# A change to a kernel

A Trainium2 kernel in raw Bass for eight cores. Each change is traced through the code before it is run; then its result is given, and at the end why.

## The inputs

From the reference program:

~~~python
kernel_name = 'mk_decoder_postln_d1_seqx_r8_95b9ea'
~~~

The reference program's inputs, by name, type and shape, before any split over the cores:

~~~text
x: float32 [16, 56, 256]
ctx_2048: float32 [16, 1500, 256]
mask_BxS2_ik0: int32 [16, 1500]
L0_attn_Wq: float32 [256, 256]
L0_attn_bq: float32 [256]
L0_attn_Wk: float32 [256, 128]
L0_attn_bk: float32 [128]
L0_attn_Wv: float32 [256, 128]
L0_attn_bv: float32 [128]
L0_attn_Wo: float32 [256, 256]
L0_attn_bo: float32 [256]
L0_attn_Wr: float32 [256, 16]
L0_attn_br: float32 [16]
L0_xattn_Wq: float32 [256, 256]
L0_xattn_bq: float32 [256]
L0_xattn_Wk: float32 [256, 256]
L0_xattn_bk: float32 [256]
L0_xattn_Wv: float32 [256, 256]
L0_xattn_bv: float32 [256]
L0_xattn_Wo: float32 [256, 256]
L0_xattn_bo: float32 [256]
L0_xattn_ln_gamma: float32 [256]
L0_xattn_ln_beta: float32 [256]
L0_xattn_residual_scale: float32 []
L0_ffn_weight_up: float32 [1024, 256]
L0_ffn_weight_down: float32 [256, 1024]
L0_ffn_norm_weight: float32 [256]
L0_ffn_gamma: float32 [256]
~~~

## The kernel

This version passes the check below. Parts that the changes do not touch are left out, as marked.

~~~python
from contextlib import ExitStack
import numpy as np
import concourse.bass as bass
from concourse import mybir
F32 = mybir.dt.float32
F32R = mybir.dt.float32r
BF16 = mybir.dt.bfloat16
I32 = mybir.dt.int32
ALU = mybir.AluOpType
ACT = mybir.ActivationFunctionType
AX = mybir.AxisListType
CORES = 8
BATCH, SEQ, D = 16, 56, 256
B = BATCH // CORES
CTX = 1500
NH, HD = 16, 16
NKV = 8
HID = 1024
SLOT = 64
KD = D // 128
HB = HID // 128
HG = 4
HN = HID // HG
CT = 125
NT = CTX // CT
NCH = 3
CH = CTX // NCH
TPC = NT // NCH
CHUNKS = B * NCH
PIECES = 2 + TPC
QUAD = 4 * SEQ
PAIR = 2 * SEQ
HQ = 2 * QUAD
RING = 4
PR = 5
CR = 3
CS = 4
WP = 4
HC = CH // 2
BEFORE = 23
LATE = (2, 2, 2, 2, 2, 1, 1, 1)
TWO_SLOTS = 10
SUMS_AT = 1
TERNARY_TILES = (3, 4, 5, 6, 7, 8, 9, 10)
FINISH_TILES = (14, 16)
LATE_ROWS_AT = 11
WARM_FIRST, WARM_OUT, WARM_NORM = 12, 3, 23
SCALE = float(HD) ** -0.5
CLIP = 50.0
EXP_MAX = float(np.exp(np.float64(CLIP)))
EXP_MIN = float(np.exp(np.float64(-CLIP)))
NEG = -1e30
MAGIC = 1.5 * 2.0 ** 23
QB = 127.0
# ... lines 55 to 57 left out
C_BV1, C_BQ2, C_BK2, C_BV2, C_BR, C_RS = 192, 194, 196, 198, 200, 201
C_HALF = 202
K_ALL = 204
W_QK, W_V, W_R, W_FIRST = 0, 384, 512, 544
def spread(ap, axis, n):
    ap = ap.unsqueeze(axis)
    shape = list(ap.shape)
    shape[axis] = n
    return ap.to_broadcast(shape)
def build(nc, x, xT, ctx_in, mask, w_first, w_o, w_q2, w_k2, w_v2, w_o2, w_up, w_down,
          rows_early, rows_late, consts, out):
    with ExitStack() as ctx:
        def sb(name, shape, dt=F32):
            return ctx.enter_context(nc.sbuf_tensor(name, shape, dt))
        def sem(name):
            return ctx.enter_context(nc.semaphore(name))
        SC = ctx.enter_context(nc.psum_tensor("SC", [128, 3, 2, 512], F32))
        A = [ctx.enter_context(nc.psum_tensor(f"A{i}", [128, 512], F32)) for i in range(2)]
        W = [SC[:, 2, i, :] for i in range(2)]
        ring = [W[0], W[1], A[0], A[1]]
        S = [SC[:, i // 2, i % 2, :] for i in range(4)]
        kc = sb("kc", [128, K_ALL])
        ident = kc[:, K_ID:K_ID + 128]
        d8 = kc[:, K_D8:K_D8 + 8]
        d2 = kc[:, C_HALF:C_HALF + 2]
        dj = kc[:, K_DJ:K_DJ + 2]
        dh = kc[0:SLOT, K_DH:K_DH + 16]
        rl = sb("rl", [128, R_LATE])
        sgam, lng_rs = (rl[:, r:r + D] for r in (R_FG, R_LNG))
        ones = sb("ones", [128, 128])
        warm_w = sb("warm_w", [128, 128], BF16)
        ones_b = sb("ones_b", [128, SLOT], BF16)
        half = sb("half", [128, 1])
        neg_half = sb("neg_half", [128, 1])
        neg_magic = sb("neg_magic", [128, 1])
        wo2 = sb("wo2", [128, KD, D])
        wk = [sb(f"wk_{s}", [128, KD, D], F32R) for s in ("hi", "lo")]
        wv = [sb(f"wv_{s}", [128, KD, D], F32R) for s in ("hi", "lo")]
# ... lines 96 to 105 left out
        rs2 = sb("rs2", [128, 1])
        mski = sb("mski", [CT, B * NT], I32)
        mscale = sb("mscale", [CT, B * NT])
        mbias = sb("mbias", [CT, B * NT])
        x1 = sb("x1", [128, D])
        x1b = sb("x1b", [128, D])
        q2 = sb("q2", [128, KD, 128])
        o2T = sb("o2T", [128, KD, 128])
        craw = sb("craw", [128, CR, 2, KD, HC])
        chi = sb("chi", [128, CS, 2, KD, HC], F32R)
        clo = sb("clo", [128, CS, 2, KD, HC], F32R)
        kst = [sb(f"kst{b}", [128, KD, CTX]) for b in range(B)]
        v2 = [sb(f"v2_{b}", [128, NT, NH // 2, 4, HD]) for b in range(B)]
        wk_raw, wv_raw = (sb(f"w{c}_raw", [128, KD * D])[:, :] for c in "kv")
        with ExitStack() as lent:
            def early(name, shape, dt=F32):
                return lent.enter_context(nc.sbuf_tensor(name, shape, dt))
# ... lines 123 to 132 left out
            qT = early("qT", [128, 2, 128])
            pe = early("pe", [128, 2 * NKV * SLOT])
            kbd = early("kbd", [128, 2, NKV * SEQ])
            vbd = early("vbd", [128, 2, NKV, 32])
            pT = early("pT", [128, NKV, 128])
            oT = rcos[:, 0:D].rearrange("p (k n) -> p k n", k=KD)
            y1 = qk[:, 0:D]
            x1T = qkr[:, 0:D].rearrange("p (k n) -> p k n", k=KD)
            er = early("er", [SLOT, SLOT])
            sg = [early(f"sg{i}", [SLOT, SEQ + 4]) for i in range(3)]
            m8 = early("m8", [SLOT, 8])
            negm = early("negm", [SLOT, SEQ], BF16)
            drop = early("drop", [SLOT, NH, SEQ], BF16)
            st_max = early("st_max", [128, NH])
            st_sum = early("st_sum", [128, NH])
            st_rec = early("st_rec", [128, NH])
            stats1 = early("stats1", [128, 6])
            mv1 = early("mv1", [128, 2])
            eps1 = early("eps1", [128, 1])
            rstd1 = early("rstd1", [128, 1])
        pe4 = pe[:, :].rearrange("p (g j k) -> p g j k", g=NKV, j=2)[:, :, :, 0:SEQ]
        pe3 = pe[:, :].rearrange("p (h k) -> p h k", k=SLOT)[:, :, 0:SEQ]
        qbd = [sb(f"qbd{b}", [128, KD, 2, SEQ]) for b in range(B)]
        P = [sb(f"P{i}", [CT, 2 * HQ]) for i in range(PR)]
        swapped = sb("swapped", [128, KD, SEQ])
        rec = sb("rec", [128, KD, SEQ])
        num = sb("num", [128, KD, SEQ])
        small = sb("small", [128, 36])
        stats2, mv2, stats3, mv3, stats4, mv4 = (
            small[:, o:o + n] for o, n in ((0, 6), (6, 2), (8, 6), (14, 2), (16, 6), (22, 2)))
        eps, eps3, rstd, rstd3, root, scale3 = (small[:, 24 + i:25 + i] for i in range(6))
        umax, least, unit, quant, s5 = (small[:, 30 + i:31 + i] for i in range(5))
        rows = craw[:, 0, :, :, :].rearrange("p h k n -> p (h k n)")
        dl, x2 = (rows[:, D * i:D * i + D] for i in range(2))
        rows_2 = craw[:, 1, :, :, :].rearrange("p h k n -> p (h k n)")
        xn, ffn, y3 = (rows_2[:, D * i:D * i + D] for i in range(3))
        th = up_raw[:, 0:HID]
        xqT = sb("xqT", [128, KD, 128], BF16)
        hT = [c[:, 0:2, :, :, :].rearrange("p c h k n -> p (c h k n)")[:, 0:HID].rearrange("p (k n) -> p k n", k=HB)
              for c in (chi, clo)]
        turned = [A[0], A[1], W[0], S[0]]
        const_in = sem("const_in")
        xT_in = sem("xT_in")
        w1_in = sem("w1_in")
        w1_rest_in = sem("w1_rest_in")
        re_in = sem("re_in")
        re_late_in = sem("re_late_in")
        x_in = sem("x_in")
        wk_in = sem("wk_in")
        wv_in = sem("wv_in")
        c0_in = [sem(f"c0_in{i}") for i in range(2)]
        c_in = [sem(f"c_in{i}") for i in range(CR)]
# ... lines 185 to 256 left out
        p2_exp = sem("p2_exp")
        p2_clip = sem("p2_clip")
        pv_done = sem("pv_done")
        den_steps = sem("den_steps")
        num_steps = sem("num_steps")
        o2_ready = sem("o2_ready")
# ... lines 263 to 281 left out
        VALUES = range(2, PIECES)
        ORDER = [(n, r) for n in range(CHUNKS) for r in (*VALUES, 0, 1)]
        RINGS = [i % RING for i in range(BEFORE)] + [(3, 0, 1)[i % 3] for i in range(len(ORDER) - BEFORE)]
        def column(p):
            r, rg = divmod(p, 4)
            return 4 * (rg % 2) + 2 * (rg // 2) + r
        def slot_of(t):
            return t % 2 if t < TWO_SLOTS else (t - TWO_SLOTS + 2) % 3
        def use_before(t):
            return max((j for j in range(t) if slot_of(j) == slot_of(t)), default=None)
        def ahead(t):
            return min(t + (2 if t < TWO_SLOTS - 2 else 3), B * NT)
        def between(t):
            return BEFORE + sum(LATE[:t]), BEFORE + sum(LATE[:t + 1])
        def chunk_in(n):
            return c_in[n % CR], 16 * (n // CR + (n % CR > 0))
        def low_count(n, h):
            return h + 1 if n == 0 else n + 2
        def bank_of(i):
            return ring[RINGS[i]]
        def last_piece(ring_bank, end):
            return max((j for j in range(end) if RINGS[j] == ring_bank), default=None)
        def k_count(i):
            return sum(r < 2 for _, r in ORDER[:i + 1])
        def v_count(i):
            return sum(r >= 2 for _, r in ORDER[:i + 1])
        def hT_group(part, g):
            n = HB // HG
            return hT[part][:, n * g:n * g + n, :].rearrange("p k n -> p (k n)")
        SUMS_NEXT = min(i for i in range(between(SUMS_AT)[1], len(ORDER)) if RINGS[i] == 3)
        def steps_with(t, tiles):
            return [step for step, tile in enumerate(tiles) if tile == t]
        def ternary_part(i, part):
            n = KD * HID // WP
            return (up_raw, down_raw)[i], slice(n * part, n * part + n)
        def at(n, r):
            return ORDER.index((n, r))
        def chunk_end(n):
            return max(at(n, r) for r in range(PIECES)) + 1
        block = ctx.enter_context(nc.Block())
        @block.sync
        def _(sp):
            def chunk(n):
                if n >= CR:
                    sp.wait_ge(clo_ready, low_count(n - CR, 1))
                sp.dma_start(craw[:, n % CR, :, :, :], ctx_in[n, :, :, :, :]).then_inc(c_in[n % CR], 16)
# ... lines 328 to 331 left out
            sp.dma_start(w1[:, :, W_QK:W_V], w_first[:, :, W_QK:W_V]).then_inc(w1_in, 16)
            sp.dma_start(kc[:, :], consts).then_inc(const_in, 16)
            sp.dma_start(re[:, R_BQK:R_BO1], rows_early[R_BQK:R_BO1].partition_broadcast(128)).then_inc(re_in, 16)
            sp.dma_start(w1[:, :, W_V:W_FIRST], w_first[:, :, W_V:W_FIRST]).then_inc(w1_rest_in, 16)
# ... lines 336 to 347 left out
            chunk(5)
            sp.dma_start(wo2[:, :, :], w_o2).then_inc(wo2_in, 16)
            sp.dma_start(rl[:, :], rows_late.partition_broadcast(128)).then_inc(rl_in, 16)
            sp.wait_ge(y3_ready, 1)
# ... lines 352 to 354 left out
        def _(te):
# ... lines 356 to 429 left out
            def masks():
                te.wait_ge(drop_ready, 1)
                for j in range(2):
                    for b in range(B):
                        rows_b = slice(32 * b, 32 * b + 32)
                        mm = te.matmul(S[j][SLOT * b:SLOT * b + SLOT, 0:NKV * SEQ], ones_b[rows_b, :],
                                       drop[rows_b, NKV * j:NKV * j + NKV, :], start=False, stop=True)
                    mm.then_inc(s1_ready, 1)
            products = ((0, 0), (1, 0), (0, 1))
            def bank_free(ring_bank, end=len(ORDER)):
                before = last_piece(ring_bank, end)
                if before is not None:
                    if ORDER[before][1] < 2:
                        te.wait_ge(k_ready, k_count(before))
                    else:
                        te.wait_ge(v_ready, v_count(before))
            def product(i, s):
                n, r = ORDER[i]
                bank = bank_of(i)
                wi, ci = products[s]
                half = (r - 2) // 2 if r >= 2 else 1
                if s == 0:
                    bank_free(RINGS[i], i)
                    if i == SUMS_NEXT:
                        te.wait_ge(w_means, 1)
                    if n == 0:
                        te.wait_ge(chi0_ready, half + 1)
                    else:
                        te.wait_ge(chi_ready, n)
                if n == 0 and r in (0, 2) and s < 2:
                    te.wait_ge((whi_ready, wlo_ready)[s], 2 - r // 2)
                if ci == 1:
                    te.wait_ge(clo_ready, low_count(n, half))
                c = (chi, clo)[ci]
                for k in range(KD):
                    first, last = s == 0 and k == 0, s == 2 and k == KD - 1
                    if r < 2:
                        mm = te.matmul(bank[:, 0:CH].rearrange("p (h n) -> p h n", h=2),
                                       wk[wi][:, k, 128 * r:128 * r + 128],
                                       c[:, n % CS, :, k, :], start=first, stop=last)
                    else:
                        at_half = CT * (r % 2)
                        mm = te.matmul(bank[0:CT, 0:D], c[:, n % CS, half, k, at_half:at_half + CT],
                                       wv[wi][:, k, :], start=first, stop=last)
                if s == 2:
                    mm.then_inc(piece_ready, 1)
            def parts(first, last, steps):
                for s in steps:
                    for i in range(first, last):
                        product(i, s)
            def pieces(first, last):
                for i in range(first, last):
                    parts(i, i + 1, range(3))
            def scores(u):
                if u < B * NT:
                    b, i = divmod(u, NT)
                    if i % TPC == 0:
                        te.wait_ge(k_ready, max(k_count(at(b * NCH + i // TPC, r)) for r in range(2)))
                    if i == 0:
                        te.wait_ge(qbd_ready, b + 1)
                    if use_before(u) is not None:
                        te.wait_ge(p2_exp, use_before(u) + 1)
                    if u == TWO_SLOTS:
                        bank_free(0)
                        bank_free(1)
                if u > 0:
                    te.wait_ge(s2_ready, u)
                for r in range(KD):
                    for rg in range(4):
                        t = u - rg // 2
                        if 0 <= t < B * NT:
                            b, i = divmod(t, NT)
                            rows_g = slice(32 * rg, 32 * rg + 32)
                            c = QUAD * (rg // 2) + PAIR * r
                            mm = te.matmul(SC[0:CT, slot_of(t), rg % 2, c:c + PAIR],
                                           kst[b][rows_g, r, CT * i:CT * i + CT], qbd[b][rows_g, r, :, :],
                                           start=rg < 2 and r == 0, stop=rg >= 2 and r == KD - 1)
                mm.then_inc(s2_ready, 1)
            def weigh(t):
                b, i = divmod(t, NT)
                te.wait_ge(p2_clip, t + 1)
                if i == 0:
                    te.wait_ge(set_den, b + 1)
                    bank_free(RING - B + b)
                if i % TPC == 0:
                    te.wait_ge(v_ready, max(v_count(at(b * NCH + i // TPC, r)) for r in range(2, PIECES)))
                for k in range(KD):
                    for e in range(2):
                        for g in range(4):
                            p = 4 * k + g
                            c = PAIR * column(p) + SEQ * e
                            mm = te.matmul(A[b][32 * g:32 * g + 32, SEQ * (2 * k + e):SEQ * (2 * k + e) + SEQ],
                                           v2[b][0:CT, i, p, 2 * e:2 * e + 2, :], P[t % PR][:, c:c + SEQ],
                                           start=i == 0 and k == e == 0, stop=i == NT - 1 and k == e == 1)
                mm.then_inc(pv_done, 1)
            def out_bias():
                te.wait_ge(rl_in, 16)
                te.wait_ge(wo2_in, 16)
                te.wait_ge(num_steps, 2)
                te.matmul(A[0][:, 0:D], ones[0:1, :], rl[0:1, R_BO2:R_BO2 + D], start=True, stop=False)
            def out_project():
                te.wait_ge(o2_ready, B)
                for k in range(KD):
                    mm = te.matmul(A[0][:, 0:D], o2T[:, k, :], wo2[:, k, :], start=False, stop=k == KD - 1)
                mm.then_inc(d3_ready, 1)
            def keep_warm(bank, n):
                for _ in range(n):
                    te.matmul(bank[:, 0:512], warm_w[:, :], spread(warm_w[:, :], 1, 4), start=True, stop=True)
            te.wait_ge(set_warm, 1)
            keep_warm(S[0], WARM_FIRST)
            parts(0, 4, range(3))
            stage1(0)
            stage1(1)
            stage1(2)
            parts(4, 6, range(3))
            stage1(3)
            parts(6, 10, range(2))
            masks()
            parts(6, 10, (2,))
            pieces(10, 12)
            parts(12, 16, range(2))
            stage1(4)
            parts(12, 16, (2,))
            stage1(5)
            pieces(16, 17)
            stage1(6)
# ... lines 556 to 561 left out
            scores(1)
            for t in range(B * NT):
                if t < len(LATE):
                    pieces(*between(t))
                for u in range(ahead(t - 1) + 1 if t else 2, ahead(t) + 1):
                    scores(u)
                weigh(t)
# ... lines 569 to 573 left out
            out_bias()
            keep_warm(SC[:, 1, 0, :], WARM_OUT)
            out_project()
            keep_warm(SC[:, 1, 0, :], WARM_NORM)
            te.wait_ge(w_ternary, 2 * WP)
            te.wait_ge(xq_ready, 1)
# ... lines 580 to 587 left out
            def turn(g):
                te.wait_ge(h_ready, g + 1)
                for k in range(HN // 128):
                    mm = te.transpose(turned[g][:, 128 * k:128 * k + 128], th[:, HN * g + 128 * k:HN * g + 128 * k + 128],
                                      ident)
                mm.then_inc(hT_ready, 1)
            def down(g, part):
                te.wait_ge((hThi_ready, hTlo_ready)[part], g + 1)
                for k in range(HB // HG * g, HB // HG * (g + 1)):
                    mm = te.matmul(W[1][:, 0:D], hT[part][:, k, :], wdn[:, k, :],
                                   start=part == 0 and k == 0, stop=part == 1 and k == HB - 1)
                return mm
            for g in range(HG - 1):
# ... lines 601 to 609 left out
        def _(se):
            def split_weights(i):
                hi, r, arrived = ((wv[0], wv_raw, wv_in), (wk[0], wk_raw, wk_in))[i]
                se.wait_ge(arrived, 16)
                se.copy(hi[:, :, :].rearrange("p k n -> p (k n)"), r).then_inc(whi_ready, 1)
            def take_piece(i):
                n, r = ORDER[i]
                b, c = divmod(n, NCH)
                bank = bank_of(i)
                se.wait_ge(piece_ready, i + 1)
                if r < 2:
                    se.activation(kst[b][:, r, CH * c:CH * c + CH], bank[:, 0:CH], ACT.Identity,
                                  bias=kc[:, C_BK2 + r:C_BK2 + r + 1]).then_inc(k_ready, 1)
                else:
                    se.copy(v2[b][0:CT, TPC * c + r - 2, :, 0:4:3, :],
                            bank[0:CT, 0:D].rearrange("p (g e d) -> p g e d", e=2, d=HD)).then_inc(v_ready, 1)
            def take_pieces(first, last):
                for i in range(first, last):
                    take_piece(i)
            def split_high(n):
                arrived, count = chunk_in(n)
                se.wait_ge(arrived, count)
                if n >= CS:
                    se.wait_ge(piece_ready, chunk_end(n - CS))
                se.copy(chi[:, n % CS, :, :, :], craw[:, n % CR, :, :, :]).then_inc(chi_ready, 1)
            def magnitudes(part):
                n = KD * HID // WP
                cols = slice(n * part, n * part + n)
                se.wait_ge(up_in, 16)
                se.activation(wup[:, :, :].rearrange("p k n -> p (k n)")[:, cols], up_raw[:, cols], ACT.Abs,
                              accum_out=wsum[:, 0, part:part + 1]).then_inc(w_abs, 1)
            def self_exponentials(j):
                se.wait_ge(s1_sub, j + 1)
                se.activation(pe4[:, :, j, :], pe4[:, :, j, :], ACT.Exp, scale=SCALE).then_inc(p1_exp, 1)
            def exponentials(t):
                se.wait_ge(s2_ready, t + 2)
                if t >= PR:
                    se.wait_ge(pv_done, t - PR + 1)
                se.activation(P[t % PR][:, :].rearrange("p (a n) -> p a n", a=2), SC[0:CT, slot_of(t), :, 0:HQ], ACT.Exp,
                              bias=mbias[:, t:t + 1], scale=mscale[:, t:t + 1]).then_inc(p2_exp, 1)
            split_weights(0)
            take_pieces(0, 4)
            se.wait_ge(set_cols, 2)
            se.wait_ge(route_ready, 1)
            se.activation(er[:, :], S[1][0:SLOT, 0:SLOT], ACT.Exp, bias=nbr[0:SLOT, :], scale=-1.0).then_inc(er_ready, 1)
            split_weights(1)
            se.wait_ge(qT_ready, 1)
            se.copy(qT[:, :, :].rearrange("p j n -> p (j n)"), S[0][:, 0:256]).then_inc(qT_copied, 1)
            split_high(1)
            take_pieces(4, 6)
            split_high(2)
            take_pieces(6, 8)
            self_exponentials(0)
            take_pieces(8, 10)
            self_exponentials(1)
            take_pieces(10, 11)
            split_high(3)
            take_pieces(11, 12)
            for part in range(2):
                magnitudes(part)
            se.wait_ge(pT_ready, 1)
            se.copy(pT[:, 0:4, :].rearrange("p g n -> p (g n)"), S[0]).then_inc(pTa_copied, 1)
            take_pieces(12, 16)
            se.wait_ge(oT_ready, 1)
            for j in range(2):
                se.activation(oT[:, j, :], S[0][:, 128 * j:128 * j + 128], ACT.Identity,
                              bias=kc[:, C_BV1 + j:C_BV1 + j + 1]).then_inc(oT_copied, 1)
            take_pieces(16, 17)
            split_high(4)
            take_pieces(17, 18)
            magnitudes(2)
            take_pieces(18, 20)
            se.wait_ge(x1T_ready, 1)
            se.copy(x1T[:, :, :].rearrange("p j n -> p (j n)"), S[2][:, 0:256]).then_inc(x1T_copied, 1)
            take_pieces(20, 22)
            se.wait_ge(q2_ready, 1)
            for r in range(KD):
                se.activation(q2[:, r, :], S[3][:, 128 * r:128 * r + 128], ACT.Identity,
                              bias=kc[:, C_BQ2 + r:C_BQ2 + r + 1]).then_inc(q2_copied, 1)
            magnitudes(3)
            take_pieces(22, BEFORE)
            se.wait_ge(set_mask, 2)
            for t in range(B * NT):
                exponentials(t)
                if t < len(LATE):
                    take_pieces(*between(t))
                if t == 1:
                    split_high(5)
            se.wait_ge(xqT_ready, 1)
            se.activation(xqT[:, 0, :], W[0][:, 0:128], ACT.Identity, bias=neg_magic[:, :]).then_inc(xqT_copied[0], 1)
            se.wait_ge(s5_ready, 1)
            for g in range(HG):
                se.wait_ge(up_ready, g + 1)
                se.activation(th[:, HN * g:HN * g + HN], S[g][:, 0:HN], ACT.Tanh, scale=s5).then_inc(tanh_ready, 1)
            for g in range(HG):
                se.wait_ge(hT_ready, g + 1)
                se.copy(hT_group(0, g), turned[g][:, 0:HN]).then_inc(hThi_ready, 1)
            se.wait_ge(y3_ready, 1)
            se.dma_start(out[1, :, :], y3[SLOT:SLOT + SEQ, :]).then_inc(y_out, 16)
        @block.gpsimd
        def _(ge):
            ge.memset(ones[:, :], 1.0).then_inc(set_ones, 1)
            ge.memset(ones_b[:, :], 1.0).then_inc(set_ones, 1)
            ge.memset(neg_half[:, :], -0.5).then_inc(set_ones, 1)
            ge.memset(neg_magic[:, :], -MAGIC).then_inc(set_ones, 1)
            ge.memset(half[:, :], 0.5).then_inc(set_ones, 1)
            ge.memset(v2[0][:, :, :, 1:3, :], 1.0).then_inc(set_den, 1)
            ge.wait_ge(x_in, 16)
            ge.wait_ge(re_late_in, 16)
            ge.wait_ge(s1_sub, 2)
            ge.tensor_tensor(xb[:, :], xt[:, :], re[:, R_BO1:R_BO1 + D], ALU.add).then_inc(xb_ready, 1)
            ge.wait_ge(set_ones, 3)
            ge.wait_ge(y1_eps, 1)
            ge.tensor_tensor(rstd1[:, :], eps1[:, :], neg_half[:, :], ALU.pow).then_inc(y1_rstd, 1)
            ge.wait_ge(qbd_ready, 2)
            ge.memset(v2[1][:, :, :, 1:3, :], 1.0).then_inc(set_den, 1)
            for o, of, power, s in ((rstd, eps, neg_half, 1), (root, eps, half, 2), (scale3, eps, neg_half, 2),
                                    (rstd3, eps3, neg_half, 3), (rstd, eps, neg_half, 4)):
# ... lines 728 to 730 left out
        def _(ve):
            heads = "p (h d) -> p h d"
            def first_high(h):
                ve.wait_ge(c0_in[h], 16)
                ve.tensor_copy(chi[:, 0, h, :, :], craw[:, 0, h, :, :]).then_inc(chi0_ready, 1)
            def first_low(h):
                ve.wait_ge(chi0_ready, h + 1)
                ve.tensor_tensor(clo[:, 0, h, :, :], craw[:, 0, h, :, :], chi[:, 0, h, :, :].bitcast(F32),
                                 ALU.subtract).then_inc(clo_ready, 1)
            def split_low(n):
                ve.wait_ge(chi_ready, n)
                if n >= CS:
                    ve.wait_ge(piece_ready, chunk_end(n - CS))
                ve.tensor_tensor(clo[:, n % CS, :, :, :], craw[:, n % CR, :, :, :],
                                 chi[:, n % CS, :, :, :].bitcast(F32), ALU.subtract).then_inc(clo_ready, 1)
            def weights_low(i):
                hi, lo, r = ((wv[0], wv[1], wv_raw), (wk[0], wk[1], wk_raw))[i]
                ve.wait_ge(whi_ready, i + 1)
                ve.tensor_tensor(lo[:, :, :].rearrange("p k n -> p (k n)"), r,
                                 hi[:, :, :].rearrange("p k n -> p (k n)").bitcast(F32), ALU.subtract)\
                  .then_inc(wlo_ready, 1)
            def down_magnitudes(part):
                ve.wait_ge(down_in, 16)
                _, cols = ternary_part(1, part)
                ve.tensor_reduce(wsum[:, 1, part:part + 1], down_raw[:, cols], AX.X, ALU.add,
                                 apply_absolute_value=True).then_inc(w_abs, 1)
            sig = [0]
            def sig_step(ins):
                sig[0] += 1
                ins.then_inc(sig_steps, 1)
            def sig_wait():
                ve.wait_ge(sig_steps, sig[0])
            def route(part):
                if part == 0:
                    ve.wait_ge(er_ready, 1)
                    sig_step(ve.tensor_scalar(er[:, :], er[:, :], 1.0, None, ALU.add))
                    sig_wait()
                    sig_step(ve.reciprocal(sg[0][:, 0:SEQ], er[:, 0:SEQ]))
                elif part <= 4:
                    now, nxt = sg[0 if part == 1 else 1 + part % 2], sg[1 + (part - 1) % 2]
                    sig_wait()
                    sig_step(ve.max(m8[:, :], now[:, :]))
                    sig_wait()
                    sig_step(ve.match_replace(nxt[:, :], m8[:, :], now[:, :], -1.0))
                else:
                    sig_wait()
                    ve.tensor_scalar(negm[:, :], sg[2][:, 0:SEQ], 0.0, NEG, ALU.is_ge, ALU.mult).then_inc(negm_ready, 1)
            def ternary(step):
                i, part = divmod(step, WP)
                r, cols = ternary_part(i, part)
                o = (wup, wdn)[i][:, :, :].rearrange("p k n -> p (k n)")[:, cols]
                below = o if i == 0 else o.bitcast(F32)
                if step == 0:
                    ve.wait_ge(w_bounds, 2)
                ve.tensor_scalar(o, r[:, cols], wneg[:, i:i + 1], None, ALU.is_lt).then_inc(w_below, 1)
                ve.wait_ge(w_below, step + 1)
                ve.scalar_tensor_tensor(o, r[:, cols], wpos[:, i:i + 1], below, ALU.is_gt, ALU.subtract)\
                  .then_inc(w_ternary, 1)
            def queries(b):
                src = q2[:, :, SLOT * b:SLOT * b + SEQ]
                ve.wait_ge(q2_copied, KD)
                ve.tensor_tensor(qbd[b][:, :, :, :], spread(src, 2, 2), spread(spread(d2, 1, KD), 3, SEQ), ALU.mult)\
                  .then_inc(qbd_ready, 1)
            ve.memset(warm_w[:, :], 1.0).then_inc(set_warm, 1)
            ve.memset(pe[:, :], 0.0).then_inc(set_zero, 1)
            ve.memset(o2T[:, :, :], 0.0).then_inc(set_zero, 1)
            ve.memset(sg[0][:, SEQ:SEQ + 4], 2.0).then_inc(set_zero, 1)
            first_high(0)
# ... lines 799 to 802 left out
            ve.wait_ge(const_in, 16)
            ve.tensor_scalar(nbr[:, :], kc[:, C_BR:C_BR + 1], -1.0, None, ALU.mult).then_inc(set_cols, 1)
            ve.tensor_scalar(rs[:, :], kc[:, C_RS:C_RS + 1], 0.0, 0.3, ALU.max, ALU.min).then_inc(set_cols, 1)
            ve.wait_ge(re_in, 16)
            ve.wait_ge(qk_ready, 1)
            ve.tensor_tensor(qk[:, :], S[2][:, 0:384], re[:, R_BQK:R_BQK + 384], ALU.add).then_inc(qk_biased, 1)
            q3, r3 = (a[:, :].rearrange(heads, d=HD) for a in (qk, qkr))
            ve.wait_ge(qk_biased, 1)
# ... lines 811 to 816 left out
            ve.wait_ge(rope_sin, 2)
            ve.tensor_tensor(qkr[:, :], qkr[:, :], rcos[:, :], ALU.add).then_inc(roped, 1)
            route(0)
            ve.wait_ge(kT_ready, 1)
            for b in range(B):
                ve.tensor_tensor(kbd[:, b, :].rearrange("p (g k) -> p g k", g=NKV),
                                 spread(S[1][:, SLOT * b:SLOT * b + SEQ], 1, NKV), spread(d8, 2, SEQ), ALU.mult)\
                  .then_inc(kbd_ready, 1)
            weights_low(1)
# ... lines 826 to 828 left out
            ve.wait_ge(negm_ready, 1)
            ve.tensor_tensor(drop[:, :, :], spread(negm[:, :], 1, NH), spread(dh, 2, SEQ), ALU.mult)\
              .then_inc(drop_ready, 1)
            split_low(1)
            ve.wait_ge(v1_ready, 1)
            for b in range(B):
                ve.tensor_tensor(vbd[:, b, :, :].rearrange("p g (j d) -> p g j d", j=2),
                                 spread(S[3][:, 128 + 128 * b:256 + 128 * b].rearrange("p (g d) -> p g d", d=HD), 2, 2),
                                 spread(spread(dj, 2, HD), 1, NKV), ALU.mult).then_inc(vbd_ready, 1)
            for j in range(2):
                ve.wait_ge(s1_ready, j + 1)
                s3 = S[j][:, 0:NKV * SEQ].rearrange("p (g k) -> p g k", g=NKV)
                ve.tensor_reduce(st_max[:, 8 * j:8 * j + 8], s3, AX.X, ALU.max).then_inc(s1_max, 1)
                ve.wait_ge(s1_max, j + 1)
                ve.tensor_tensor(pe4[:, :, j, :], s3, spread(st_max[:, 8 * j:8 * j + 8], 2, SEQ), ALU.subtract)\
                  .then_inc(s1_sub, 1)
            ve.wait_ge(mask_in, 16)
            ve.tensor_scalar(mbias[:, :], mski[:, :], 0.5, None, ALU.is_gt).then_inc(set_mask, 1)
            ve.wait_ge(set_mask, 1)
            ve.tensor_scalar(mscale[:, :], mbias[:, :], SCALE, None, ALU.mult).then_inc(mask_read, 1)
            ve.wait_ge(mask_read, 1)
            ve.tensor_scalar(mbias[:, :], mbias[:, :], CLIP, -CLIP, ALU.mult, ALU.add).then_inc(set_mask, 1)
            ve.wait_ge(p1_exp, 2)
            ve.tensor_reduce(st_sum[:, :], pe3, AX.X, ALU.add).then_inc(p1_sum, 1)
            ve.wait_ge(p1_sum, 1)
            ve.reciprocal(st_rec[:, :], st_sum[:, :]).then_inc(p1_rec, 1)
            ve.wait_ge(p1_rec, 1)
            ve.tensor_tensor(pe3, pe3, spread(st_rec[:, :], 2, SEQ), ALU.mult).then_inc(p1_norm, 1)
            split_low(2)
            ve.wait_ge(pT_ready, 2)
# ... lines 859 to 861 left out
            ve.wait_ge(xb_ready, 1)
            ve.tensor_tensor(y1, S[1][:, 0:D], xb[:, :], ALU.add).then_inc(y1_ready, 1)
            ve.wait_ge(y1_ready, 1)
            ve.bn_stats(stats1[:, :], y1).then_inc(y1_stats, 1)
            ve.wait_ge(y1_stats, 1)
            ve.bn_aggr(mv1[:, :], stats1[:, :]).then_inc(y1_aggr, 1)
            ve.wait_ge(y1_aggr, 1)
            ve.tensor_scalar(eps1[:, :], mv1[:, 1:2], 1e-5, None, ALU.add).then_inc(y1_eps, 1)
            ve.wait_ge(y1_rstd, 1)
            ve.tensor_scalar(x1[:, :], y1, mv1[:, 0:1], rstd1[:, :], ALU.subtract, ALU.mult).then_inc(y1_normed, 1)
# ... lines 872 to 876 left out
            def late_rows():
                ve.wait_ge(rl_in, 16)
                ve.wait_ge(set_cols, 2)
                ve.tensor_scalar(lng_rs, lng_rs, rs[:, :], None, ALU.mult).then_inc(gain_ready, 1)
                ve.tensor_tensor(rs2[:, :], rs[:, :], rs[:, :], ALU.mult).then_inc(gain_ready, 1)
                ve.wait_ge(y1_normed, 1)
                ve.tensor_tensor(x1b[:, :], x1[:, :], rl[:, R_LNB:R_LNB + D], ALU.add).then_inc(x1b_ready, 1)
            def finish(b, part):
                blocks = A[b][:, 0:2 * PAIR].rearrange("p (k e q) -> p e k q", k=KD, e=2)
                low, high = (kc[:, C_HALF + e:C_HALF + e + 1] for e in range(2))
                if part == 0:
                    ve.wait_ge(pv_done, NT * (b + 1))
                    ve.tensor_scalar(swapped[:, :, :], blocks[:, 1], low, None, ALU.mult).then_inc(den_steps, 1)
                    ve.wait_ge(den_steps, 4 * b + 1)
                    ve.scalar_tensor_tensor(swapped[:, :, :], blocks[:, 0], high, swapped[:, :, :],
                                            ALU.mult, ALU.add).then_inc(den_steps, 1)
                    ve.wait_ge(den_steps, 4 * b + 2)
                    ve.stream_shuffle(rec[:, :, :], swapped[:, :, :], [(i + HD) % 32 for i in range(32)])\
                      .then_inc(den_steps, 1)
                    ve.tensor_scalar(num[:, :, :], blocks[:, 0], low, None, ALU.mult).then_inc(num_steps, 1)
                else:
                    ve.wait_ge(den_steps, 4 * b + 3)
                    ve.reciprocal(rec[:, :, :], rec[:, :, :]).then_inc(den_steps, 1)
                    ve.wait_ge(num_steps, 3 * b + 1)
                    ve.scalar_tensor_tensor(num[:, :, :], blocks[:, 1], high, num[:, :, :], ALU.mult, ALU.add)\
                      .then_inc(num_steps, 1)
                    ve.wait_ge(den_steps, 4 * b + 4)
                    ve.wait_ge(num_steps, 3 * b + 2)
                    ve.tensor_tensor(num[:, :, :], num[:, :, :], rec[:, :, :], ALU.mult).then_inc(num_steps, 1)
                    ve.wait_ge(num_steps, 3 * b + 3)
                    ve.tensor_tensor(o2T[:, :, SLOT * b:SLOT * b + SEQ], num[:, :, :],
                                     spread(kc[:, C_BV2:C_BV2 + KD], 2, SEQ), ALU.add).then_inc(o2_ready, 1)
            for t in range(B * NT):
                b, i = divmod(t, NT)
                ve.wait_ge(p2_exp, t + 1)
                ve.tensor_scalar(P[t % PR][:, :], P[t % PR][:, :], EXP_MAX, EXP_MIN, ALU.min, ALU.max).then_inc(p2_clip, 1)
                if t == 0:
                    for part in range(2, WP):
                        down_magnitudes(part)
                if t == 1:
                    split_low(5)
                if t == SUMS_AT + 1:
                    ve.wait_ge(w_sums, 1)
                    ve.tensor_reduce(wscale[:, :], A[1][:, 0:2 * WP].rearrange("p (i w) -> p i w", w=WP), AX.X, ALU.add)\
                      .then_inc(w_means, 1)
                    ve.wait_ge(w_means, 1)
                    ve.tensor_scalar(wscale[:, :], wscale[:, :], 1.0 / (D * HID), 1e-8, ALU.mult, ALU.max)\
                      .then_inc(w_means, 1)
                    ve.wait_ge(w_means, 2)
                    ve.tensor_scalar(wpos[:, :], wscale[:, :], 0.5, None, ALU.mult).then_inc(w_bounds, 1)
                    ve.tensor_scalar(wneg[:, :], wscale[:, :], -0.5, None, ALU.mult).then_inc(w_bounds, 1)
                if t == LATE_ROWS_AT:
                    late_rows()
                    ve.tensor_scalar(sgam, sgam, wscale[:, 1:2], None, ALU.mult)\
                      .then_inc(sgam_ready, 1)
                for step in steps_with(t, TERNARY_TILES):
                    ternary(step)
                for part in steps_with(t, FINISH_TILES):
                    finish(0, part)
            for part in range(2):
                finish(1, part)
            steps = [0]
            def step(ins):
                steps[0] += 1
                ins.then_inc(t_steps, 1)
            def wait_steps():
                ve.wait_ge(t_steps, steps[0])
            ve.wait_ge(gain_ready, 2)
            ve.wait_ge(x1b_ready, 1)
            ve.wait_ge(d3_ready, 1)
            step(ve.bn_stats(stats2, A[0][:, 0:D]))
            wait_steps()
            step(ve.bn_aggr(mv2, stats2))
            wait_steps()
            ve.tensor_scalar(eps, mv2[:, 1:2], rs2[:, :], 1e-5, ALU.mult, ALU.add).then_inc(eps_ready, 1)
            step(ve.scalar_tensor_tensor(dl, A[0][:, 0:D], mv2[:, 0:1], lng_rs, ALU.subtract, ALU.mult))
            wait_steps()
            ve.wait_ge(pow_done, 1)
            step(ve.scalar_tensor_tensor(x2, dl, rstd, x1b[:, :], ALU.mult, ALU.add))
            wait_steps()
            step(ve.bn_stats(stats3, x2))
            wait_steps()
            step(ve.bn_aggr(mv3, stats3))
            wait_steps()
            mean, var = mv3[:, 0:1], mv3[:, 1:2]
            ve.tensor_scalar(eps, var, 1.0 + 1e-6, 1e-11, ALU.mult, ALU.add).then_inc(eps_ready, 1)
            step(ve.scalar_tensor_tensor(xn, x2, mean, rl[:, R_NW:R_NW + D], ALU.subtract, ALU.mult))
            ve.tensor_scalar(eps3, var, 1e-5, None, ALU.add).then_inc(eps_ready, 1)
            wait_steps()
            step(ve.tensor_reduce(umax, xn, AX.X, ALU.max, apply_absolute_value=True))
            ve.wait_ge(pow_done, 2)
            step(ve.tensor_scalar(least, root, 1e-8, None, ALU.mult))
            wait_steps()
            step(ve.tensor_scalar(unit, umax, least, 1.0 / QB, ALU.max, ALU.mult))
            wait_steps()
            step(ve.reciprocal(quant, unit))
            wait_steps()
            ve.tensor_scalar(xn, xn, quant, MAGIC, ALU.mult, ALU.add).then_inc(xq_ready, 1)
            ve.wait_ge(sgam_ready, 1)
            ve.wait_ge(w_bounds, 2)
            ve.wait_ge(pow_done, 3)
            ve.tensor_scalar(s5, unit, scale3, wpos[:, 0:1], ALU.mult, ALU.mult).then_inc(s5_ready, 1)
            ve.wait_ge(xqT_ready, 2)
            ve.tensor_scalar(xqT[:, 1, :], W[1][:, 0:128], -MAGIC, None, ALU.add).then_inc(xqT_copied[1], 1)
            ve.wait_ge(pow_done, 4)
            ve.tensor_scalar(x2, x2, mean, rstd3, ALU.subtract, ALU.mult).then_inc(x2_kept, 1)
            for g in range(HG):
                ve.wait_ge(tanh_ready, g + 1)
                units = th[:, HN * g:HN * g + HN]
                ve.scalar_tensor_tensor(units, units, 1.0, S[g][:, 0:HN], ALU.add, ALU.mult).then_inc(h_ready, 1)
            for g in range(HG):
                ve.wait_ge(hThi_ready, g + 1)
# ... lines 989 to 994 left out
            ve.wait_ge(y3_steps, 1)
            ve.scalar_tensor_tensor(y3, x2, 2.0, ffn, ALU.mult, ALU.add).then_inc(y3_steps, 1)
            ve.wait_ge(y3_steps, 2)
            ve.bn_stats(stats4, y3).then_inc(y3_steps, 1)
            ve.wait_ge(y3_steps, 3)
            ve.bn_aggr(mv4, stats4).then_inc(y3_steps, 1)
            ve.wait_ge(y3_steps, 4)
            ve.tensor_scalar(eps, mv4[:, 1:2], 1e-5, None, ALU.add).then_inc(eps_ready, 1)
            ve.wait_ge(pow_done, 5)
            ve.tensor_scalar(y3, y3, mv4[:, 0:1], rstd, ALU.subtract, ALU.mult).then_inc(y3_ready, 1)
def kernel(**inputs):
# ... lines 1006 to 1008 left out
    def by_partition(w):
        return w.reshape(-1, 128, w.shape[1]).transpose(1, 0, 2)
    def flat(w):
        return by_partition(w).reshape(128, -1)
    order = np.concatenate([np.arange(HD) + HD * h for j in range(2) for h in range(j, NH, 2)])
    twice = np.concatenate([np.arange(HD) + HD * (h // 2) for h in range(NH)])
    w_r = np.zeros((D, 32), np.float32)
    w_r[:, :NH] = a["L0_attn_Wr"]
    p = np.arange(128)[:, None]
    consts = np.zeros((128, K_ALL), np.float32)
    consts[:, K_ID:K_ID + 128] = p == np.arange(128)
    consts[:, K_D8:K_D8 + 8] = p // HD == np.arange(8)
    consts[:, K_DJ:K_DJ + 2] = p // SLOT == np.arange(2)
    heads = np.concatenate([np.arange(j, NH, 2) for j in range(2)])
# ... lines 1023 to 1025 left out
    for b in range(B):
        r = slice(SLOT * b, SLOT * b + SEQ)
        consts[r, K_COS:K_COS + HD] = np.tile(np.cos(freqs), 2)
# ... lines 1029 to 1062 left out
    for core in range(CORES):
# ... lines 1064 to 1067 left out
    args = [nc.dram_tensor(f"in_{k}", feeds[0][f"in_{k}"].shape, mybir.dt.from_np(feeds[0][f"in_{k}"].dtype),
                           kind="ExternalInput").ap() for k in names]
    out = nc.dram_tensor("out", (B, SEQ, D), F32, kind="ExternalOutput").ap()
# ... lines 1071 to 1074 left out
~~~

## The check

Each version is built for the chip and then run in the instruction-level simulator with its race detector on. The run must end, and the outputs must be finite and agree with the reference within bounds. A version can fail by a data race, a semaphore race, a deadlock, NaN or inf, wrong values, a read of memory that it has not written, or a refusal by the build. The simulator fills memory that was never written with NaN and refuses most reads of bytes that still belong to an earlier tile.

## Change 1, to the kernel above

~~~diff
--- before.py
+++ after.py
@@ -507,28 +507,35 @@
                 mm.then_inc(s2_ready, 1)
             def weigh(t):
                 b, i = divmod(t, NT)
+                last = t == B * NT - 1
                 te.wait_ge(p2_clip, t + 1)
                 if i == 0:
                     te.wait_ge(set_den, b + 1)
                     bank_free(RING - B + b)
                 if i % TPC == 0:
                     te.wait_ge(v_ready, max(v_count(at(b * NCH + i // TPC, r)) for r in range(2, PIECES)))
-                for k in range(KD):
-                    for e in range(2):
-                        for g in range(4):
-                            p = 4 * k + g
-                            c = PAIR * column(p) + SEQ * e
-                            mm = te.matmul(A[b][32 * g:32 * g + 32, SEQ * (2 * k + e):SEQ * (2 * k + e) + SEQ],
-                                           v2[b][0:CT, i, p, 2 * e:2 * e + 2, :], P[t % PR][:, c:c + SEQ],
-                                           start=i == 0 and k == e == 0, stop=i == NT - 1 and k == e == 1)
+                for groups in ((0, 2), (1, 3)) if last else ((0, 1, 2, 3),):
+                    if last and groups[0] == 1:
+                        te.wait_ge(p2_clip, t + 2)
+                    for k in range(KD):
+                        for e in range(2):
+                            for g in groups:
+                                p = 4 * k + g
+                                c = PAIR * column(p) + SEQ * e
+                                mm = te.matmul(A[b][32 * g:32 * g + 32, SEQ * (2 * k + e):SEQ * (2 * k + e) + SEQ],
+                                               v2[b][0:CT, i, p, 2 * e:2 * e + 2, :], P[t % PR][:, c:c + SEQ],
+                                               start=i == 0 and k == e == 0, stop=i == NT - 1 and k == e == 1)
                 mm.then_inc(pv_done, 1)
             def out_bias():
                 te.wait_ge(rl_in, 16)
                 te.wait_ge(wo2_in, 16)
                 te.wait_ge(num_steps, 2)
                 te.matmul(A[0][:, 0:D], ones[0:1, :], rl[0:1, R_BO2:R_BO2 + D], start=True, stop=False)
+                for k in range(KD):
+                    te.matmul(A[0][:, 0:D], spread(kc[:, C_BV2 + k], 1, 128), wo2[:, k, :], start=False, stop=False)
             def out_project():
-                te.wait_ge(o2_ready, B)
+                te.wait_ge(num_steps, 3)
+                te.wait_ge(o2_ready, 1)
                 for k in range(KD):
                     mm = te.matmul(A[0][:, 0:D], o2T[:, k, :], wo2[:, k, :], start=False, stop=k == KD - 1)
                 mm.then_inc(d3_ready, 1)
@@ -645,8 +652,10 @@
                 se.wait_ge(s2_ready, t + 2)
                 if t >= PR:
                     se.wait_ge(pv_done, t - PR + 1)
-                se.activation(P[t % PR][:, :].rearrange("p (a n) -> p a n", a=2), SC[0:CT, slot_of(t), :, 0:HQ], ACT.Exp,
-                              bias=mbias[:, t:t + 1], scale=mscale[:, t:t + 1]).then_inc(p2_exp, 1)
+                for a in range(2) if t == B * NT - 1 else (slice(0, 2),):
+                    se.activation(P[t % PR][:, :].rearrange("p (a n) -> p a n", a=2)[:, a, :],
+                                  SC[0:CT, slot_of(t), a, 0:HQ], ACT.Exp, bias=mbias[:, t:t + 1],
+                                  scale=mscale[:, t:t + 1]).then_inc(p2_exp, 1)
             split_weights(0)
             take_pieces(0, 4)
             se.wait_ge(set_cols, 2)
@@ -695,6 +704,12 @@
                     take_pieces(*between(t))
                 if t == 1:
                     split_high(5)
+            blocks = A[1][:, 0:2 * PAIR].rearrange("p (k e q) -> p e k q", k=KD, e=2)
+            low = kc[:, C_HALF:C_HALF + 1]
+            se.wait_ge(pv_done, B * NT)
+            se.wait_ge(num_steps, 3)
+            se.activation(swapped[:, :, :], blocks[:, 1], ACT.Identity, scale=low).then_inc(den_steps, 1)
+            se.activation(num[:, :, :], blocks[:, 0], ACT.Identity, scale=low).then_inc(num_steps, 1)
             se.wait_ge(xqT_ready, 1)
             se.activation(xqT[:, 0, :], W[0][:, 0:128], ACT.Identity, bias=neg_magic[:, :]).then_inc(xqT_copied[0], 1)
             se.wait_ge(s5_ready, 1)
@@ -902,14 +917,14 @@
                       .then_inc(num_steps, 1)
                     ve.wait_ge(den_steps, 4 * b + 4)
                     ve.wait_ge(num_steps, 3 * b + 2)
-                    ve.tensor_tensor(num[:, :, :], num[:, :, :], rec[:, :, :], ALU.mult).then_inc(num_steps, 1)
-                    ve.wait_ge(num_steps, 3 * b + 3)
-                    ve.tensor_tensor(o2T[:, :, SLOT * b:SLOT * b + SEQ], num[:, :, :],
-                                     spread(kc[:, C_BV2:C_BV2 + KD], 2, SEQ), ALU.add).then_inc(o2_ready, 1)
+                    ve.tensor_tensor(o2T[:, :, SLOT * b:SLOT * b + SEQ], num[:, :, :], rec[:, :, :], ALU.mult)\
+                      .then_inc(num_steps, 1)
             for t in range(B * NT):
                 b, i = divmod(t, NT)
-                ve.wait_ge(p2_exp, t + 1)
-                ve.tensor_scalar(P[t % PR][:, :], P[t % PR][:, :], EXP_MAX, EXP_MIN, ALU.min, ALU.max).then_inc(p2_clip, 1)
+                for a in range(2) if t == B * NT - 1 else (slice(0, 2),):
+                    ve.wait_ge(p2_exp, t + 2 if a == 1 else t + 1)
+                    part = P[t % PR][:, :].rearrange("p (a n) -> p a n", a=2)[:, a, :]
+                    ve.tensor_scalar(part, part, EXP_MAX, EXP_MIN, ALU.min, ALU.max).then_inc(p2_clip, 1)
                 if t == 0:
                     for part in range(2, WP):
                         down_magnitudes(part)
@@ -933,8 +948,20 @@
                     ternary(step)
                 for part in steps_with(t, FINISH_TILES):
                     finish(0, part)
-            for part in range(2):
-                finish(1, part)
+            blocks = A[1][:, 0:2 * PAIR].rearrange("p (k e q) -> p e k q", k=KD, e=2)
+            low, high = (kc[:, C_HALF + e:C_HALF + e + 1] for e in range(2))
+            ve.wait_ge(den_steps, 5)
+            ve.scalar_tensor_tensor(swapped[:, :, :], blocks[:, 0], high, swapped[:, :, :], ALU.mult, ALU.add)\
+              .then_inc(den_steps, 1)
+            ve.wait_ge(den_steps, 6)
+            ve.stream_shuffle(rec[:, :, :], swapped[:, :, :], [(i + HD) % 32 for i in range(32)]).then_inc(den_steps, 1)
+            ve.wait_ge(den_steps, 7)
+            ve.reciprocal(rec[:, :, :], rec[:, :, :]).then_inc(den_steps, 1)
+            ve.wait_ge(num_steps, 4)
+            ve.scalar_tensor_tensor(num[:, :, :], blocks[:, 1], high, num[:, :, :], ALU.mult, ALU.add).then_inc(num_steps, 1)
+            ve.wait_ge(den_steps, 8)
+            ve.wait_ge(num_steps, 5)
+            ve.tensor_tensor(o2T[:, :, SLOT:SLOT + SEQ], num[:, :, :], rec[:, :, :], ALU.mult).then_inc(o2_ready, 1)
             steps = [0]
             def step(ins):
                 steps[0] += 1
~~~

### Trace

1. Hunks in order.
- `weigh`: for t = 23 the groups run as (0, 2) then (1, 3), with a `p2_clip` wait between; touches A[1] and P[3].
- `out_bias`: adds two matmuls of `kc` bias columns with `wo2` into A[0].
- `out_project`: waits `num_steps` 3 and `o2_ready` 1.
- `exponentials`: tile 23 is split into two activations over SC slot 0; `p2_exp` ends at 25.
- ScalarE tail: two new activations read A[1] and write `swapped` and `num`; they increment `den_steps` and `num_steps`.
- `finish`: the bias add goes, and the product is written straight to `o2T`.
- Clip loop: tile 23 is split; `p2_clip` ends at 25.
- VectorE tail: `finish(1, ...)` is unrolled by hand, starting behind ScalarE's first step.

2. Does half `a` of P match the groups? `column(p)` is 4*(rg%2) + 2*(rg//2) + r. Groups 0 and 2 give columns 0 to 3, times PAIR = 112, plus 56e: elements 0 to 447. Groups 1 and 3 give 448 to 895. HQ = 448, so the first half is exactly what groups 0 and 2 read. The scores use `SC[..., rg % 2, ...]`, the same split. The mapping holds.

3. Counts of the split tile. At t = 0 the slice form is used: ScalarE gives `p2_exp` 1, VectorE waits 1 and gives `p2_clip` 1. At t = 12 the values are 13. At t = 23 ScalarE gives 24 and 25. VectorE waits 24 for a = 0 and `t + 2` = 25 for a = 1. The slice compared with 1 is false, so other tiles wait t + 1. TensorE waits 24, then 25 before `groups[0] == 1`. Each semaphore has one incrementing engine. TensorE reads half 0 while VectorE writes half 1, which are disjoint columns. `scores(24)` supplies `s2_ready` 25, which `t + 2` needs. These waits can be met.

4. PSUM state in the last `weigh`. `start` needs i == 0 and here i = 11, so no bits are cleared. Each group writes its own quadrant of A[1] at the same columns as before. `pv_done` 24 is on the final matmul, and the Trainium skill's TensorE page says matmuls complete in program order. Reordering the groups leaves the sums intact.

5. Are the bias matmuls legal and correct? `kc[:, C_BV2 + k]` is one column, broadcast to 128 columns as the stationary operand; `wo2[:, k, :]` is the 256-column moving operand. Both are fp32 with K = 128. They add sum_p bv2[p,k]*wo2[p,k,n] to every row, which equals the removed add carried through the projection. Padding rows now get a bias too; they are not stored. `wo2_in` is waited for. `kc` was read by the VectorE work behind `num_steps` 2, after its `const_in` wait. The first matmul has `start=True` and the others accumulate in A[0].

6. Is A[0] free in `out_bias`? For b = 0, `num_steps` 2 comes from the last read of A[0]; the earlier readers completed through `den_steps` 3. The following product reads only `num` and `rec`. It now writes `o2T` and raises `num_steps` to 3, which `out_project` waits for. Since b = 0 no longer increments `o2_ready`, the value 1 means b = 1 is done.

7. The two-engine semaphores. VectorE brings `den_steps` to 4 and `num_steps` to 3 at tile 16; its third num step waited for `den_steps` 4. ScalarE waits `num_steps` 3, then raises `den_steps` to 5 and `num_steps` to 4. VectorE waits 5, makes 6, 7 and 8, waits `num_steps` 4 and makes 5. No wait can be met by a wrong increment and no cycle forms. The old `swapped`, `rec` and `num` were last read before `num_steps` 3, so overwriting them is ordered.

8. What runs beside what in A[1]? ScalarE issues:
`se.activation(swapped[:, :, :], blocks[:, 1], ACT.Identity, scale=low).then_inc(den_steps, 1)`
`se.activation(num[:, :, :], blocks[:, 0], ACT.Identity, scale=low).then_inc(num_steps, 1)`
VectorE then does `ve.wait_ge(den_steps, 5)` and a `scalar_tensor_tensor` reading `blocks[:, 0]`. The 5 is raised when the first activation completes. The second is next on ScalarE with nothing between, and also reads `blocks[:, 0]`. Is there a wait separating that read from VectorE's? `ve.wait_ge(num_steps, 4)` would, but it stands only after the reciprocal, three instructions later. ScalarE's second read does not wait for VectorE either. So both engines read A[1], one 2 KiB bank, across all four quadrants, with no order.

9. Do reads alone matter? The Trainium skill's PSUM page says two engines on one bank × quadrant collide, ScalarE read with VectorE read included, even on identical bytes, and that colliding readers mostly receive wrong data. The window is immediate: one increment releases VectorE just as ScalarE starts its second activation. Elsewhere the printed code separates such pairs: `xqT` reads W[0] on ScalarE and W[1] on VectorE, and `tanh_ready` stands between the two reads of S[g]. The overlap here is therefore a genuine unordered bank conflict.

10. The remaining places. The later read of `blocks[:, 1]` is behind `num_steps` 4 and is clean. `keep_warm` writes slot 1, bank 0; tile 23 uses slot (23-10+2)%3 = 0 and tile 21 used slot 1, finished before `p2_clip` 25. The activations take a [128, 1] scale and write fp32 SBUF, which is legal. Lines after the `weigh` loop are left out and nothing is assumed of them.

11. Weighing: counts, halves, bias algebra and buffer reuse hold. The single fault is the read of A[1] by ScalarE's second activation against VectorE's first tail instruction. The forecast is a reported PSUM bank conflict. The remaining doubt is whether the detector counts a read against a read.

Verdict before the run: it fails with a data race (chance of passing: 30 in 100).

### Result

The version failed with a data race.

~~~text
PsumBankConflict: PSUM bank conflict (core 0): DVE READ(A1) and the earlier Activation READ(A1) both use PSUM bank 7, partitions 0-31, and nothing orders them: the earlier instruction is Activation instruction #84 and engine DVE is only synchronized with Activation instructions through #83.
Prior Instruction I-1441 : ACT Activation out=[dt.float32@num_set:[[112, 128], [1, 112]]] in=[dt.float32@A1_set:[[512, 128], [112, 2], [1, 56]], 0, dt.float32@kc_set+202:[[204, 128], [1, 1]], 0] func=ActivationFunctionType.Identity  update:S[num_steps]++1
Current Instruction I-1713 : DVE TensorScalarPtr wait:S[den_steps]>=5 out=[dt.float32@swapped_set:[[112, 128], [1, 112]]] in=[dt.float32@A1_set:[[512, 128], [112, 2], [1, 56]], dt.float32@kc_set+203:[[204, 128], [1, 1]], dt.float32@swapped_set:[[112, 128], [1, 112]]] op0=AluOpType.mult reverse0=False op1=AluOpType.add reverse1=False apply_transpose=False is_tensor_scalar_addr=False is_scalar_tensor_tensor=True is_tensor_tensor_scan=False negate_second_output=False  update:S[den_steps]++1
~~~

## Trying a fix

Step 8 found it: Activation #84, I-1441 writing `num`, still reads A1 when `den_steps` 5, from #83, releases DVE's I-1713 onto the same bank 7. The repair puts that activation's `num_steps` 4 before DVE's first tail read; the existing wait comes too late.

~~~diff
--- before.py
+++ after.py
@@ -952,4 +952,5 @@
             low, high = (kc[:, C_HALF + e:C_HALF + e + 1] for e in range(2))
             ve.wait_ge(den_steps, 5)
+            ve.wait_ge(num_steps, 4)
             ve.scalar_tensor_tensor(swapped[:, :, :], blocks[:, 0], high, swapped[:, :, :], ALU.mult, ALU.add)\
               .then_inc(den_steps, 1)
~~~

Both ScalarE reads of A[1] now complete before VectorE's first tail read. ScalarE needs only `pv_done` 24 and `num_steps` 3, both reached before that wait, so no cycle forms. The later `num_steps` 4 wait becomes redundant, and VectorE's own increment to 5 still follows it. No count changes. The remaining risk is a second fault hidden by the first, in the new bias matmuls or in a left-out line that uses these semaphores. Chance of passing: 90 in 100.

The patched version passed the check.

The pass confirms that `num_steps` 4 orders both ScalarE reads before VectorE's first tail read, and the check reported no second fault behind the first; the patched version was not run on a chip. The patch cures the fault and adds no order beyond what the shared bank needs. It gives up the overlap of ScalarE's second activation with VectorE's first tail step.

## Why change 1 failed

The rule comes from the Trainium skill's PSUM page: two engines may not access one bank × quadrant at once, reads included. Before the change, VectorE made all these tail reads of `A[1]` itself, in `finish(1, part)`, after waiting for the last `pv_done`, so no ScalarE read of the bank could meet them.

A chip would be harmed when the reads overlap: the page measured error status 1004 and mostly wrong data for ScalarE and VectorE reads together. This kernel was not run on one.

The trace in hindsight. The forecast of the change was right, and step 8 decided it. Step 9 rightly took read against read as a conflict.

Step 6 is false in a detail. It says "the earlier readers completed through `den_steps` 3". The read of `blocks[:, 0]` into `num` is counted by `num_steps` 1, which the later read waits for, so its conclusion stands.

These numbers recount correctly: halves of 448, `p2_exp` and `p2_clip` ending at 25, slot 0 for tile 23 and slot 1 for tile 21.

The first result settles the doubt in step 11: the detector does count two reads. Step 10 left the omitted lines after the `weigh` loop open; the patched version passed with them in place.

To carry over. When PSUM reads are divided between ScalarE and VectorE, check each pair of accesses, reads included, to the same bank and 32-partition quadrant: one must be ordered after the other. Where one engine waits for the other's counts, its waits before the access must together cover every such access that could still be running, and not only the one whose result it needs.
